# A change to a kernel

A Trainium2 kernel in raw Bass. Each change is traced through the code before it is run; then its result is given, and at the end why.

## The inputs

From the reference program:

~~~python
kernel_name = 'mk_decoder_postln_d1_seqx_r8_75a005'
~~~

The reference program's inputs, by name, type and shape:

~~~text
x: float32 [32, 64, 256]
ctx_2048: float32 [32, 64, 256]
L0_attn_Wq: float32 [256, 2048]
L0_attn_bq: float32 [2048]
L0_attn_Wc: float32 [256, 1]
L0_attn_bc: float32 [1]
L0_attn_Wk: float32 [256, 128]
L0_attn_bk: float32 [128]
L0_attn_Wv: float32 [256, 128]
L0_attn_bv: float32 [128]
L0_attn_Wlk: float32 [256, 2048]
L0_attn_blk: float32 [2048]
L0_attn_Wlv: float32 [256, 2048]
L0_attn_blv: float32 [2048]
L0_attn_qn_w: float32 [128]
L0_attn_kn_w: float32 [128]
L0_attn_sink_k: float32 [16, 128]
L0_attn_sink_v: float32 [16, 128]
L0_attn_Wo: float32 [2048, 256]
L0_attn_bo: float32 [256]
L0_xattn_Wh: float32 [2, 128, 128]
L0_xattn_wg_w: float32 [256, 256]
L0_xattn_wo_w: float32 [256, 256]
L0_xattn_gn_gamma: float32 [256]
L0_xattn_gn_beta: float32 [256]
L0_ffn_Wr: float32 [8, 256]
L0_ffn_Wg: float32 [8, 176, 256]
L0_ffn_Wu: float32 [8, 176, 256]
L0_ffn_Wd: float32 [8, 256, 176]
L0_ffn_Wsg: float32 [352, 256]
L0_ffn_Wsu: float32 [352, 256]
L0_ffn_Wsd: float32 [256, 352]
~~~

## The kernel

This version passes the check below. Parts that the changes do not touch are left out, as marked.

~~~python
from contextlib import ExitStack
import numpy as np
import concourse.bass as bass
from concourse import mybir
F32 = mybir.dt.float32
F32R = mybir.dt.float32r
BF16 = mybir.dt.bfloat16
U32 = mybir.dt.uint32
I32 = mybir.dt.int32
ALU = mybir.AluOpType
ACT = mybir.ActivationFunctionType
AX_X = mybir.AxisListType.X
P = 128
B, S, D = 32, 64, 256
TOK = B * S
TILES = TOK // P
KD = D // P
NH, HD = 16, 128
G = 4
ST = NH // G
STEPS = TILES * ST
GW = G * HD
BLK = 16
NC = S // BLK
NE_ = B * NC
# ... lines 26 to 31 left out
RH = D // HD
NE, EF, SF = 8, 176, 352
# ... lines 34 to 37 left out
CHUNKS = TILES // CH
CT = CH * P
PARTS = 3
# ... lines 41 to 47 stand in the diff
CW_BANKS = (4, 5, 6, 7, 0, 2, 1, 4)
EH = EF // 2
# ... lines 50 to 55 left out
XD = D + 2
# ... lines 57 to 64 left out
def wait(eng, sem, value):
    if not (isinstance(value, int) and value <= 0):
        eng.wait_ge(sem, value)
def carry(nc, stats):
    nc.vector.tensor_copy(stats[:, 101:102], stats[:, 0:1])
def program(nc, a, out, scratch):
    with ExitStack() as ctx:
        def sb(name, shape, dt=F32):
# ... lines 73 to 85 stand in the diff
            "rot_c": sb("rot_c", [P, 2, HD]),
            "rot_s": sb("rot_s", [P, 2, ROT]),
            "ckT": sb("ckT", [P, NE_]),
            "sink_rows": sb("sink_rows", [P, D]),
            "stats": sb("stats", [P, 128]),
            "w_parts": sb("w_parts", [P, CT], BF16),
            "wds_raw": sb("wds_raw", [P, 2, D]),
# ... lines 93 to 100 stand in the diff
        mem["routed_rows"] = routed_rows
        mem["cleared"] = ctx.enter_context(nc.semaphore("cleared"))
        mem["bo_loaded"] = ctx.enter_context(nc.semaphore("bo_loaded"))
        mem["sinks_placed"] = ctx.enter_context(nc.semaphore("sinks_placed"))
        mem["scattered"] = [ctx.enter_context(nc.semaphore(f"scattered{f}")) for f in range(CHUNKS)]
# ... lines 106 to 119 stand in the diff
def prologue(nc, a, scratch, mem, banks):
    w_split, wo, ident = mem["w_split"], mem["wo"], mem["ident"]
# ... lines 122 to 125 left out
    spare = arena[:, 8192:KEPT0]
    cw = mem["x1_flat"]
    late = arena[:, KEPT0:ARENA]
# ... lines 129 to 142 left out
    norm_w = late[:, 2240:2496].rearrange("p (k d) -> p k d", k=2)
    sink_vT = late[:, 2496:2512]
    blvT = late[:, 2512:2528]
    bv_c = late[:, 2528:2529]
    bc_b = late[:, 2529:2530]
    logit = late[:, 2530:2546]
    weight = late[:, 2546:2562]
    one = [late[:, 2562 + i:2563 + i] for i in range(6)]
    mask = late[:, 2568:2568 + G * NK]
# ... lines 152 to 158 stand in the diff
            mem["used"].append(handle.num)
            return handle
# ... lines 161 to 170 left out
        cw_ready, cw_by_act, cw_by_dve = sem("cw_ready"), sem("cw_by_act"), sem("cw_by_dve")
# ... lines 172 to 180 left out
        def _(sp):
            sp.dma_start(x_blk, a["x"].rearrange("(e r) d -> e r d", r=BLK)).then_inc(loaded_blk, 16)
            sp.dma_start(x_t, a["xT"].rearrange("(k p) n -> p k n", p=P)[:, :, 0:P]).then_inc(x_loaded, 16)
            sp.dma_start(wo[:, :, :], a["Wo"].rearrange("(h p) n -> p h n", p=P)).then_inc(loaded_wo, 16)
# ... lines 185 to 192 left out
            for g in range(ST):
                for i, name in enumerate(("bq", "blk")):
                    sp.dma_start(mem["qk_bias"][:, i, g * GW:(g + 1) * GW],
                                 a[name][:, g * GW:(g + 1) * GW].partition_broadcast(P)).then_inc(mem["bias_loaded"][min(g, 1)], 16)
# ... lines 197 to 202 stand in the diff
            act.dma_start(bc_b, a["bc"].partition_broadcast(P)).then_inc(loaded_blk, 16)
            for dst, src in ((sink_vT, a["sink_vT"]), (blvT, a["blvT"])):
                act.dma_start(dst, src).then_inc(loaded_sink, 16)
            act.dma_start(ident[:, :], a["ident"]).then_inc(ident_loaded, 16)
            act.dma_start(whT, a["WhT"].rearrange("h e d -> e h d")).then_inc(whT_loaded, 16)
            def high(i, k):
                src, hi, _ = halves_of(i, k)
                nc.scalar.activation(hi, src, ACT.Copy).then_inc(split_hi, 1)
# ... lines 211 to 218 stand in the diff
                             (wv6, a["Wv"].rearrange("(k p) n -> p k n", p=P)),
                             (bk_b, a["bk"].partition_broadcast(P)), (bv_c, a["bvT"])):
                act.dma_start(dst, src).then_inc(loaded_entry_w, 16)
            for dst, src in ((cos_e, a["cos_entry"]), (sin_e, a["sin_entry"]),
# ... lines 223 to 225 left out
                act.dma_start(dst, src).then_inc(loaded_const, 16)
# ... lines 227 to 233 left out
            nc.scalar.activation(entryT, banks[0][:, 0:KD * P].rearrange("p (k e) -> p k e", k=KD),
                                 ACT.Copy).then_inc(entryT_copied, 1)
            act.wait_ge(cv_raw, 1)
            nc.scalar.activation(cvT, banks[2][:, 0:P], ACT.Identity, bias=bv_c).then_inc(cvT_done, 1)
            for i in (0, 2):
                act.wait_ge(cw_ready, i + 1)
                nc.scalar.activation(cw[:, 2 * i * D:2 * (i + 1) * D], banks[CW_BANKS[i]][:, :], ACT.Copy,
                                     scale=0.5).then_inc(cw_by_act, 1)
# ... lines 242 to 244 left out
            for i in (4, 6, 7):
                act.wait_ge(cw_ready, i + 1)
                nc.scalar.activation(cw[:, 2 * i * D:2 * (i + 1) * D], banks[CW_BANKS[i]][:, :], ACT.Copy,
                                     scale=0.5).then_inc(cw_by_act, 1)
        @block.gpsimd
        def _(pool):
# ... lines 251 to 257 left out
            pool.dma_start(mem["sink_rows"][SINK0 + NH:SINK0 + SINKS, :], a["bo"]).then_inc(bo_loaded, 16)
# ... lines 259 to 261 left out
            nc.gpsimd.tensor_scalar(sink_l[:, SINK0:SINK0 + (lw + 1) * (NH - 1) + 1:lw + 1], sink_vT, 0.5, None,
                                    ALU.mult).then_inc(pool_own, 1)
            pool.wait_ge(pool_own, 5)
            nc.gpsimd.tensor_scalar(sink_l[:, lw - 1::lw], blvT, 0.5, None, ALU.mult).then_inc(sink_l_ready, 1)
# ... lines 266 to 270 left out
            nc.gpsimd.tensor_scalar(one[1], one[0], 1.0 / HD, RMS_EPS, ALU.mult, ALU.add).then_inc(pool_own, 1)
# ... lines 272 to 274 left out
        def _(dve):
# ... lines 276 to 286 left out
            nc.vector.tensor_scalar(logit, logit, one[3], None, ALU.subtract).then_inc(w_logits, 1)
# ... lines 288 to 292 left out
            for r in range(BLK):
                nc.vector.tensor_scalar(diag[:, r, :], ident[:, :], weight[:, r:r + 1], None, ALU.mult).then_inc(diag_ready, 1)
            def low(i, k):
                src, hi, lo = halves_of(i, k)
# ... lines 297 to 302 left out
            nc.vector.tensor_copy(mem["identb"][:, :], ident[:, :]).then_inc(identb_ready, 1)
# ... lines 304 to 336 left out
            nc.vector.tensor_tensor(rows, banks[3][SINK0:SINK0 + SINKS, 0:D], rows, ALU.add).then_inc(sink_rows_done, 1)
            for i in (1, 3, 5):
                dve.wait_ge(cw_ready, i + 1)
                nc.vector.tensor_scalar(cw[:, 2 * i * D:2 * (i + 1) * D], banks[CW_BANKS[i]][:, :], 0.5, None,
                                        ALU.mult).then_inc(cw_by_dve, 1)
# ... lines 342 to 347 left out
        def _(pe):
# ... lines 349 to 375 left out
            for i in range(NH // 2):
                if CW_BANKS[i] == 1:
                    pe.wait_ge(ck_sumsq, 1)
                if i == CW_AGAIN:
                    pe.wait_ge(cw_by_act, 1)
                nc.tensor.matmul(banks[CW_BANKS[i]][:, :], cvT, wo[:, 2 * i:2 * i + 2, :], start=True, stop=True).then_inc(cw_ready, 1)
            pe.wait_ge(sink_rows_done, 1)
            pe.wait_ge(ck_ready, 1)
            nc.tensor.transpose(banks[3][:, D:D + P], ck_rot, ident[:, :]).then_inc(ck_turned, 1)
            pe.wait_ge(cw_by_act, 2)
# ... lines 386 to 392 left out
def store_cw(eng, scratch, mem, half):
    to = scratch.rearrange("(b h c) n -> c b h n", h=NH, c=NC)
    cw = mem["x1_flat"].rearrange("p (h n) -> p h n", h=NH)
    cols = slice(half * NH // 2, (half + 1) * NH // 2)
    for c in range(NC):
        eng.dma_start(to[c, :, cols, :], cw[c::NC, cols, :]).then_inc(mem["cw_stored"], 16)
def attention(nc, a, scratch, mem, banks):
    cursor = [0]
    def carve(n):
        cursor[0] += n
        return mem["arena"][:, cursor[0] - n:cursor[0]]
    qk_b = carve(2 * GW)
    squares = carve(2 * GW)
    rot = [carve(2 * GW), carve(2 * GW)]
# ... lines 407 to 413 stand in the diff
    p_comp = carve(PC + NH)
    pcT = carve(P)
    cw_t = carve(D)
    x_t = carve(D).rearrange("p (k n) -> p k n", k=KD)
    x_res = carve(D)
    h_sb = carve(D)
    assert cursor[0] <= KEPT0
    cursor[0] = KEPT0
# ... lines 422 to 428 stand in the diff
    ss, inv = stats[:, 8:16], stats[:, 16:24]
    mx, sums, rsums = stats[:, 24:32], stats[:, 32:40], stats[:, 40:48]
    bn, mv, rstd, var_eps = stats[:, 48:54], stats[:, 54:56], stats[:, 56:57], stats[:, 57:58]
    ms = stats[:, 64:72]
    rms_eps, ln_eps = stats[:, 104:112], stats[:, 112:113]
    bank_q, bank_k, bank_v, bank_t0, bank_t1, bank_s, bank_p, bank_o = banks
    with ExitStack() as ctx:
        def sem(name):
            handle = ctx.enter_context(nc.semaphore(name))
            mem["used"].append(handle.num)
            return handle
# ... lines 440 to 443 left out
        q_turned, k_turned, qT_copied, kT_copied = sem("q_turned"), sem("k_turned"), sem("qT_copied"), sem("kT_copied")
        ck_placed, scored, maxed, s_shifted = sem("ck_placed"), sem("scored"), sem("maxed"), sem("s_shifted")
        exped, e_summed, e_recip, probs = sem("exped"), sem("e_summed"), sem("e_recip"), sem("probs")
        p_turned, pT_copied, ctx_ready, ctx_copied = sem("p_turned"), sem("pT_copied"), sem("ctx_ready"), sem("ctx_copied")
        x_loaded, res_loaded, cw_loaded = sem("x_loaded"), sem("res_loaded"), sem("cw_loaded")
        x_high, x_split = sem("x_high"), sem("x_split")
        pc_turned, pcT_copied, o_ready = sem("pc_turned"), sem("pcT_copied"), sem("o_ready")
# ... lines 451 to 456 stand in the diff
            return not isinstance(s0, int) or 0 <= s0 + g - lag < STEPS
        def tiles(eng, tile):
            tile(0, 0)
            tile(1, ST)
            with eng.Fori(2, TILES) as t:
                tile(t, t * ST)
            tile(TILES, STEPS)
        @block.sync
        def _(sp):
            xT = a["xT"].rearrange("(k p) (t n) -> t p k n", p=P, n=P)
            xr = a["x"].rearrange("(t p) d -> t p d", p=P)
            cwr = scratch.rearrange("(t r) n -> t r n", r=P)
            def at(view, t):
                return view[t] if isinstance(t, int) else view[bass.ds(t, 1)][0]
# ... lines 471 to 473 left out
            def rest(t):
                wait(sp, h_summed, t)
# ... lines 476 to 486 stand in the diff
            clear(0)
# ... lines 488 to 502 stand in the diff
                wait(pe, free, s)
                n = 0
                for k in range(KD):
                    for xs, part in ((x_hi, 0), (x_lo, 0), (x_hi, 1)):
                        last = nc.tensor.matmul(bank[:, :], xs[:, k, :], w_split[:, i, part, k, g * GW:(g + 1) * GW],
# ... lines 508 to 510 left out
            def tile(t, s0):
                for g in range(ST):
                    s = s0 + g
                    if isinstance(t, int) and t == 0 and g == 2:
# ... lines 515 to 537 stand in the diff
                            nc.tensor.matmul(bank_o[:, 0:D], pcT, cw_t, start=False, stop=False)
                            nc.tensor.matmul(bank_o[:, 0:D], sinkT[SINK0:SINK0 + SINKS, :],
                                             mem["sink_rows"][SINK0:SINK0 + SINKS, :], start=False,
                                             stop=True).then_inc(o_ready, 1)
                    if has(s0, g, 3):
# ... lines 543 to 549 left out
                        if g == 2:
                            nc.tensor.transpose(bank_p[0:PC + NH, 256:256 + P], p_comp, ident[:, :]).then_inc(pc_turned, 1)
                    if has(s0, g, 2):
                        wait(pe, s_shifted, s - 2)
                        wait(pe, kT_copied, s - 1)
                        wait(pe, qT_copied, s - 1)
# ... lines 556 to 567 left out
                    if has(s0, g, 3):
                        wait(pe, pT_copied, s - 2)
                        wait(pe, v_copied, s - 2)
                        wait(pe, qT_copied, min(s - 1, STEPS) if isinstance(s, int) else s - 1)
# ... lines 572 to 575 left out
                    if has(s0, g, 0):
# ... lines 577 to 582 left out
        def _(act):
            def tile(t, s0):
# ... lines 585 to 597 stand in the diff
                            wait(act, pc_turned, t)
                        wait(act, ctx_ready, s - 3)
                        if isinstance(t, int) and t == 0 and g == 3:
                            act.wait_ge(zeroed, 5)
                        src = bank_p[:, 0:256].rearrange("p (a q) -> p a q", a=2)
                        for hj in range(2):
                            for b in range(2):
                                last = nc.scalar.activation(pT[b * S:(b + 1) * S, hj::2, b * S:(b + 1) * S],
                                                            src[hj * S:(hj + 1) * S, :, b * S:(b + 1) * S], ACT.Copy)
                        last.then_inc(pT_copied, 1)
                        if g == 2:
                            wait(act, o_ready, t - 1)
                            for b in range(2):
                                nc.scalar.activation(pcT[b * PC:(b + 1) * PC, b * S:(b + 1) * S],
                                                     bank_p[0:PC, 256 + b * S:256 + (b + 1) * S], ACT.Copy)
                            nc.scalar.activation(sinkT[SINK0:SINK0 + NH, :], bank_p[PC:PC + NH, 256:256 + P],
                                                 ACT.Copy).then_inc(pcT_copied, 1)
                    if has(s0, g, 2):
                        wait(act, s_shifted, s - 1)
# ... lines 617 to 623 stand in the diff
                        wait(act, summed_sq, s)
# ... lines 625 to 630 stand in the diff
            nc.vector.memset(pT, 0.0).then_inc(zeroed, 1)
            nc.vector.memset(pcT, 0.0).then_inc(zeroed, 1)
            nc.vector.memset(sinkT[SINK0:P, :], 1.0).then_inc(zeroed, 1)
            def split(t):
# ... lines 635 to 638 left out
                nc.vector.tensor_tensor(x_lo, x_t, x_hi.bitcast(F32), ALU.subtract).then_inc(x_split, 1)
            def tile(t, s0):
                for g in range(ST):
# ... lines 642 to 651 left out
                        rr = heads(r, 2 * G)[:, :, 0:ROT]
                        nc.vector.tensor_tensor(rr, rr, heads(rot_part, 2 * G), ALU.add).then_inc(rotated, 1)
# ... lines 654 to 659 stand in the diff
                        wait(dve, h_stats, t)
                        carry(nc, stats)
                        nc.vector.bn_aggr(mv, bn).then_inc(h_mv, 1)
                    if has(s0, g, 2):
# ... lines 664 to 670 left out
                        nc.vector.tensor_tensor(shifted[:, :, S:NK], sc[:, :, S:NK], over(mx[:, G:2 * G], NC + 1),
                                                ALU.subtract).then_inc(s_shifted, 1)
# ... lines 673 to 680 left out
                    if has(s0, g, 2):
# ... lines 682 to 689 left out
                        nc.vector.tensor_tensor(heads(p_loc, G), e_sb[:, :, 0:S], over(rsums[:, 0:G], S), ALU.mult)
                        if gg == 0:
                            wait(dve, pc_turned, t)
                        nc.vector.tensor_tensor(p_comp[:, gg * G * NC:(gg + 1) * G * NC].rearrange("p (h c) -> p h c", h=G),
# ... lines 694 to 699 stand in the diff
                                                ALU.add).then_inc(k_biased, 1)
                        wait(dve, k_turned, s - 1)
                        wait(dve, q_biased, s + 1)
                        wait(dve, k_biased, s + 1)
                        nc.vector.tensor_tensor(
# ... lines 705 to 714 stand in the diff
        def _(pool):
            pool.dma_start(ctx_sink := p_comp[:, 0:NH], a["sink_kT"]).then_inc(sinks_placed, 16)
# ... lines 717 to 720 left out
            def tile(t, s0):
                for g in range(ST):
                    s = s0 + g
                    if has(s0, g, 1):
# ... lines 725 to 728 left out
                        src = qk_b.rearrange("p (i h d) -> p i h d", i=2, h=G)
# ... lines 730 to 745 left out
                        nc.gpsimd.tensor_tensor(r, r, over(inv, HD), ALU.mult).then_inc(normed, 1)
                    if g == ST - 1 and has(s0, 0, ST):
                        rsqrt_var(t - 1)
                    if has(s0, g, 1):
                        gg = (g + ST - 1) % ST
                        tt = t if g else t - 1
                        src = (ckT_at(tt)).rearrange("p (b c) -> p b c", b=2)
# ... lines 753 to 757 left out
            def rsqrt_var(t):
                wait(pool, h_mv, t + 1)
                nc.gpsimd.tensor_tensor(var_eps, mv[:, 1:2], ln_eps, ALU.add).then_inc(var_ready, 1)
                wait(pool, var_ready, t + 1)
                nc.gpsimd.tensor_tensor(rstd, var_eps, neg_half[:, 0:1], ALU.pow).then_inc(rstd_ready, 1)
            tiles(pool, tile)
def mixing(nc, a, mem, psum):
    arena, x1, ident = mem["arena"], mem["x1"], mem["ident"]
# ... lines 766 to 770 left out
    def carve(n):
        cursor[0] += n
        assert cursor[0] <= ARENA - 2 * TILES * D
        return low[:, cursor[0] - n:cursor[0]]
    gT = [carve(D) for _ in range(2)]
    cT = [carve(RING * D).rearrange("p (h n) -> p h n", h=RH) for _ in range(2)]
    gram, wh = mem["gram"], mem["wh"]
# ... lines 778 to 782 left out
    wd_raw = mem["wo"][0:EH, :, :]
    wds_raw = [mem["wds_raw"][:, 0, :], mem["wds_raw"][:, 1, :], mem["sink_rows"][:, :]]
    gu, wd, wds, _ = ffn_weights(mem)
    wo_w, gamma, beta, wr, before = ffn_small(mem)
    b_xg = [psum[:, i * 512:(i + 1) * 512] for i in range(2)]
    b_v = [psum[:, (2 + i) * 512:(2 + i) * 512 + D] for i in range(2)]
    b_s = psum[:, 6 * 512:7 * 512]
    with ExitStack() as ctx:
# ... lines 791 to 796 stand in the diff
        s_closed, decayed, mix_ready = sem("s_closed"), sem("decayed"), sem("mix_ready")
        raw_loaded, ffn_hi, ffn_lo, wd_loaded = mem["raw_loaded"], sem("ffn_hi"), sem("ffn_lo"), sem("wd_loaded")
        wd_hi_ready, wds_high, small_loaded = sem("wd_hi_ready"), sem("wds_high"), sem("small_loaded")
        block = ctx.enter_context(nc.Block())
        quarter = {t0 + q: (kind, q) for kind, t0 in (("gate", 0), ("down", 5), ("up", 10)) for q in range(4)}
        def buffer(t):
            return first_ctx(mem) if t == 0 else cT[t // RING % 2][:, :, t % RING * P:(t % RING + 1) * P]
        def quarter_of(kind, part, q):
# ... lines 805 to 807 left out
            v = raw if part is None else gu[:, int(kind == "up"), part]
            return v[:, q // 2, q % 2 * FALL // 2:(q % 2 + 1) * FALL // 2]
        @block.sync
        def _(sp):
            cTv = a["ctxT"].rearrange("(h p) n -> p h n", p=P)
            def load(t0, n):
                sp.dma_start(cT[t0 // RING % 2][:, :, t0 % RING * P:(t0 % RING + n) * P],
# ... lines 815 to 822 stand in the diff
            for i in range(SFT):
                sp.dma_start(wds_raw[i][0:srows(i), :], a["down"][NE * EF + i * P:NE * EF + i * P + srows(i), :]).then_inc(wds_loaded, 16)
            sp.wait_ge(v_ready, RING)
            load(2 * RING, RING)
# ... lines 827 to 829 left out
            sp.wait_ge(v_ready, 2 * RING)
            load(3 * RING, RING)
            sp.dma_start(decay[0:S, :], a["decay"]).then_inc(decay_loaded, 16)
            for dst, src in ((wo_w, a["wo_w"].rearrange("(k p) n -> p k n", p=P)), *[(gb[:, k:k + 1], a[name][:, k * P:(k + 1) * P].rearrange("o p -> p o"))
                               for gb, name in ((gamma, "gn_gamma"), (beta, "gn_beta")) for k in range(KD)], (wr, a["WrT"].rearrange("(k p) e -> p k e", p=P)),
                             (before, a["before"].partition_broadcast(P))):
                sp.dma_start(dst, src).then_inc(small_loaded, 16)
# ... lines 837 to 849 stand in the diff
                        pe.wait_ge(mem["ctx_loaded"], 16)
                    else:
                        pe.wait_ge(cT_loaded[t // RING % 2], 16 * (t // (2 * RING) + 1))
                    for h in range(RH):
                        last = nc.tensor.matmul(b_xg[i][:, D + h * P:D + (h + 1) * P], gram[:, h, :], buffer(t)[:, h, :],
# ... lines 855 to 860 stand in the diff
                    last.then_inc(v_ready, 1)
                if t > 0:
                    wait(pe, xg_copied, t)
                    for b in range(2):
                        for h in range(RH):
                            c = h * P + b * S
                            last = nc.tensor.matmul(b_s[0:S, h * S:(h + 1) * S], gT[1 - i][:, c:c + S], x1T[:, t - 1, c:c + S],
# ... lines 868 to 873 stand in the diff
            for t in range(TILES):
                kind, q = quarter.get(t, (None, 0))
                if kind in ("gate", "up"):
                    act.wait_ge(raw_loaded, 16 * KD * (1 if kind == "gate" else 2))
                    nc.scalar.activation(quarter_of(kind, 0, q), quarter_of(kind, None, q), ACT.Copy).then_inc(ffn_hi, 1)
                wait(act, xg_ready, t + 1)
                nc.scalar.activation(x1T[:, t, :], b_xg[t % 2][:, 0:D], ACT.Copy)
                wait(act, s_added, t - 1)
                nc.scalar.activation(gT[t % 2], b_xg[t % 2][:, D:2 * D], ACT.Copy).then_inc(xg_copied, 1)
# ... lines 883 to 887 left out
        def _(dve):
            nc.vector.memset(mixT, 0.0).then_inc(zeroed, 1)
            nc.vector.memset(zero, 0.0).then_inc(zeroed, 1)
            for t in range(TILES):
                wait(dve, v_ready, t + 1)
                nc.vector.tensor_copy(v_all[:, t, :], b_v[t % 2]).then_inc(v_stored, 1)
                kind, q = quarter.get(t, (None, 0))
                if kind == "down":
                    dve.wait_ge(wd_loaded, 32)
                    nc.vector.tensor_copy(quarter_of(kind, 0, q), quarter_of(kind, None, q)).then_inc(wd_hi_ready, 1)
                elif kind is not None:
                    dve.wait_ge(ffn_hi, q + 1 + 4 * (kind == "up"))
                    nc.vector.tensor_tensor(quarter_of(kind, 1, q), quarter_of(kind, None, q),
                                            quarter_of(kind, 0, q).bitcast(F32), ALU.subtract).then_inc(ffn_lo, 1)
            dve.wait_ge(s_closed, 1)
            dve.wait_ge(decay_loaded, 16)
            nc.vector.tensor_tensor(mix[0:S, :], b_s[0:S, 0:RH * S], decay[0:S, :], ALU.mult).then_inc(decayed, 1)
# ... lines 905 to 909 left out
            dve.wait_ge(v_stored, TILES)
# ... lines 911 to 930 left out
RING = 4
# ... lines 932 to 945 left out
def feed_forward(nc, a, mem, psum, out, routed_rows, y_rows, f32r):
    arena, x1, ident, stats = mem["arena"], mem["x1"], mem["ident"], mem["stats"]
    x1_row = mem["x1_row"]
# ... lines 949 to 954 left out
    def carve(n):
        cursor[0] += n
        assert cursor[0] <= FFN_KEPT0
        return low[:, cursor[0] - n:cursor[0]]
# ... lines 959 to 968 left out
    wo_w, gamma, beta, wr, before = ffn_small(mem)
# ... lines 970 to 982 left out
    wg = mem["wg"]
# ... lines 984 to 1035 left out
    with ExitStack() as ctx:
        def sem(name):
            return ctx.enter_context(nc.semaphore(name))
        o_ready, o_stats, o_mv, o_neg, o_var, o_rstd, o_bias = [sem("o_" + n) for n in ("ready", "stats", "mv", "neg", "var", "rstd", "bias")]
        n_ready, n_turned, n_scaled, wy_ready, mixed = [sem(n) for n in ("n_ready", "n_turned", "n_scaled", "wy_ready", "mixed")]
        gate_ready, gate_stored = sem("gate_ready"), sem("gate_stored")
        h_ready, h_stats, h_mv, h_neg, h_var, h_rstd, h_bias = [sem("h_" + n) for n in ("ready", "stats", "mv", "neg", "var", "rstd", "bias")]
# ... lines 1043 to 1056 left out
        first_in, both_in, t_stats, t_mv, t_neg, t_var, t_rstd, t_bias, t_normed, stored = [
            sem("t_" + n) for n in ("first_in", "both_in", "stats", "mv", "neg", "var", "rstd", "bias", "normed", "stored")]
# ... lines 1059 to 1062 left out
        def has(b):
            return 0 <= b < NBLK
        @block.sync
        def _(sp):
            def load(b):
                wait(sp, ys_ready, b - XS + 1)
                r = sp.value_load(row_of[0:1, b:b + 1], min_val=0, max_val=ROWS - P)
                sp.dma_start(xs[b % XS], routed_rows[bass.ds(r, P), :]).then_inc(xs_loaded[b % XS], 16)
# ... lines 1071 to 1085 left out
            for q in range(CHUNKS):
# ... lines 1087 to 1089 left out
                sp.dma_start(o[:, q * CH:(q + 1) * CH, :], four(x1, q)).then_inc(stored, 16)
            sp.wait_ge(stored, 16 * CHUNKS)
        @block.tensor
        def _(pe):
# ... lines 1094 to 1135 left out
            def count(f):
# ... lines 1137 to 1145 left out
                src = seen if f else zero[:, 0:NE]
# ... lines 1147 to 1317 left out
        def _(act):
# ... lines 1319 to 1321 left out
            def norm(src, dst, buffers):
                _, _, rstd, _, bias = buffers
# ... lines 1324 to 1338 left out
            def norm_x2(f):
                act.wait_ge(h_bias, f + 1)
                norm(lambda t: y[f % 2][:, t * D:(t + 1) * D], lambda t: x1[:, f * CH + t, :], norm_h).then_inc(x2_ready, 1)
            def copy_x2T(f):
# ... lines 1343 to 1348 left out
                nc.scalar.activation(x2T[f], b_f[f % 2], ACT.Copy).then_inc(x2T_copied, 1)
# ... lines 1350 to 1352 left out
            def raise_x2(f):
                act.wait_ge(x2T_copied, f + 1)
                wait(act, u_ready, SFT * f)
                nc.scalar.activation(x2_hi, x2T[f].rearrange("p (k n) -> p k n", k=KD), ACT.Copy).then_inc(high, 1)
# ... lines 1357 to 1361 left out
            def hid_up(f, i):
# ... lines 1363 to 1365 left out
                nc.scalar.activation(hid_hi[j % 2][0:n, :], hid[j % 2][0:n, :], ACT.Copy).then_inc(hid_high, 1)
# ... lines 1367 to 1412 left out
            def xs_high(b):
                act.wait_ge(xs_turned, b + 1)
                wait(act, gu_done, b - 1)
                nc.scalar.activation(xh[b % 2], b_x[b % 2].rearrange("p (k n) -> p k n", k=KD), ACT.Copy).then_inc(xh_ready, 1)
# ... lines 1417 to 1420 left out
            def h_high(b):
                act.wait_ge(h_turned, b + 1)
                wait(act, y_done, b - 1)
                nc.scalar.activation(hh[b % 2], b_h[b % 2], ACT.Copy).then_inc(hh_ready, 1)
            def keep(b):
                act.wait_ge(y_done, b + 1)
                if b >= YS:
                    act.wait_ge(y_sent[b % YS], 16 * (b // YS))
                nc.scalar.activation(ys[b % YS], b_y[b % 2], ACT.Identity, scale=xs[b % XS][:, D + 1:D + 2]).then_inc(ys_ready, 1)
# ... lines 1430 to 1442 left out
            for q in range(CHUNKS):
                act.wait_ge(t_bias, q + 1)
                norm(lambda t: x1[:, q * CH + t, :], lambda t: x1[:, q * CH + t, :], norm_o if q % 2 else norm_h).then_inc(t_normed, 1)
        @block.vector
        def _(dve):
# ... lines 1448 to 1456 left out
            def moments(srcs, buffers, stats_sem, mv_sem, neg_sem, n):
                mv, _, _, neg, _ = buffers
# ... lines 1459 to 1467 left out
                nc.vector.tensor_scalar(neg.unsqueeze(2), mv[:, :, 0:1], -1.0, None, ALU.mult).then_inc(neg_sem, 1)
# ... lines 1469 to 1473 left out
            def gate_n(f):
                dve.wait_ge(n_scaled, f + 1)
                dve.wait_ge(gate_stored, f + 1)
                nc.vector.tensor_tensor(turned[f % 2], turned[f % 2], gateT[:, f * CH * D:(f + 1) * CH * D], ALU.mult).then_inc(wy_ready, 1)
            def moments_h(f):
                dve.wait_ge(mixed, f + 1)
                dve.wait_ge(n_turned, f + 1)
                nc.vector.tensor_tensor(tok(y[f % 2]), tok(b_f[f % 2]), four(x1, f), ALU.add).then_inc(h_ready, 1)
# ... lines 1482 to 1660 left out
        def _(pool):
# ... lines 1662 to 1667 left out
            def rsqrt(buffers, eps, neg_sem, var_sem, rstd_sem, bias_sem, n):
                mv, ve, rstd, neg, bias = buffers
# ... lines 1670 to 1766 left out
    before = (np.arange(NE)[None] < np.arange(NE)[:, None]).astype(np.float32).reshape(1, -1)
# ... lines 1768 to 1770 left out
def kernel(**inputs):
# ... lines 1772 to 1801 left out
    scratch = nc.dram_tensor("cw_scratch", (NE_ * NH, D), F32, kind="Internal").ap()
# ... lines 1803 to 1805 left out
~~~

## The check

Each version is built for the chip and then run in the instruction-level simulator with its race detector on. The run must end, and the outputs must be finite and agree with the reference within bounds. A version can fail by a data race, a semaphore race, a deadlock, NaN or inf, wrong values, a read of memory that it has not written, or a refusal by the build. The simulator fills memory that was never written with NaN and refuses most reads of bytes that still belong to an earlier tile.

## Change 1, to the kernel above

~~~diff
--- before.py
+++ after.py
@@ -41,7 +41,7 @@
 RMS_EPS = 1e-6
 LN_EPS = 1e-5
 GN_EPS = 1e-3
-KEPT0 = 9728
+KEPT0 = 9600
 ARENA = KEPT0 + 2848
 SCALE = float(HD) ** -0.5
 CW_AGAIN = NH // 2 - 1
@@ -73,13 +73,9 @@
             return ctx.enter_context(nc.sbuf_tensor(name, shape, dt))
         mem = {
             "w_split": sb("w_split", [P, 3, 2, KD, NH * HD], F32R),
-            "wo": sb("wo", [P, NH, D]),
-            "x1_row": sb("x1", [P, TILES, XD]),
             "arena": sb("arena", [P, ARENA]),
             "x_parts": sb("x_parts", [P, 2, KD, P], F32R),
             "gram": sb("gram", [P, RH, HD]),
-            "wh": sb("wh", [P, RH, HD]),
-            "wg": sb("wg", [P, KD, D]),
             "ident": sb("ident", [P, P]),
             "identb": sb("identb", [P, P], BF16),
             "maskb": sb("maskb", [P, G * NK], BF16),
@@ -93,8 +89,7 @@
         }
         routed_rows = nc.dram_tensor("routed_rows", (ROWS, XD), F32, kind="Internal").ap()
         y_rows = nc.dram_tensor("y_rows", (2 * TOK + ROWS, D), F32, kind="Internal").ap()
-        mem["x1"] = mem["x1_row"][:, :, 0:D]
-        mem["x1_flat"] = mem["x1_row"][:, :, :].rearrange("p t d -> p (t d)")[:, 0:TILES * D]
+        mem["x1_rows"] = nc.dram_tensor("x1_rows", (TILES, P, D), F32, kind="Internal").ap()
         psum = ctx.enter_context(nc.psum_tensor("psum", [P, 8 * 512], F32))
         banks = [psum[:, i * 512:(i + 1) * 512] for i in range(8)]
         mem["used"] = []
@@ -106,14 +101,23 @@
         mem["first_sent"] = [[ctx.enter_context(nc.semaphore(f"first_sent{i}{t}")) for t in range(CH)] for i in range(2)]
         mem["y_sent"] = [ctx.enter_context(nc.semaphore(f"y_sent{i}")) for i in range(YS)]
         mem["cw_stored"] = ctx.enter_context(nc.semaphore("cw_stored"))
-        mem["wg_loaded"] = ctx.enter_context(nc.semaphore("wg_loaded"))
+        mem["x1_stored"] = ctx.enter_context(nc.semaphore("x1_stored"))
         mem["ctx_loaded"] = ctx.enter_context(nc.semaphore("ctx_loaded"))
         mem["raw_loaded"] = ctx.enter_context(nc.semaphore("raw_loaded"))
         mem["bias_loaded"] = [ctx.enter_context(nc.semaphore(f"bias_loaded{i}")) for i in range(2)]
         with nc.sbuf_tensor("qk_bias", [P, 2, NH * HD], F32) as qk_bias:
             mem["qk_bias"] = qk_bias
-            prologue(nc, a, scratch, mem, banks)
-            attention(nc, a, scratch, mem, banks)
+            with nc.sbuf_tensor("wo_raw", [P, NH, D], F32, side="right") as wo, \
+                    nc.sbuf_tensor("x_block", [P, TILES * D], F32, side="right") as x_block:
+                mem["wo"], mem["x1_flat"] = wo, x_block[:, :]
+                prologue(nc, a, scratch, mem, banks)
+            with nc.sbuf_tensor("wo_parts", [P, 2, NH, D], F32R, side="right") as wo_parts, \
+                    nc.sbuf_tensor("ctx_parts", [P, 2, GW], F32R, side="right") as ctx_parts:
+                mem["wo_parts"], mem["ctx_parts"] = wo_parts, ctx_parts
+                attention(nc, a, scratch, mem, banks)
+            for name, shape in (("wo", [P, NH, D]), ("x1_row", [P, TILES, XD]), ("wh", [P, RH, HD]), ("wg", [P, KD, D])):
+                mem[name] = ctx.enter_context(nc.sbuf_tensor(name, shape, F32, side="right"))
+            mem["x1"] = mem["x1_row"][:, :, 0:D]
             mixing(nc, a, mem, psum)
         with nc.sbuf_tensor("ffn_parts", [P, 2 * NH * HD], F32R) as ffn_parts:
             feed_forward(nc, a, mem, psum, out, routed_rows, y_rows, ffn_parts)
@@ -152,7 +156,7 @@
     lw = SINK0 + SINKS
     sink_l = spare[:, 0:NH * lw]
     x_t = first_ctx(mem)
-    whT = mem["wg"][:, 0, :].rearrange("p (h d) -> p h d", h=RH)
+    whT = late[:, 0:256].rearrange("p (h d) -> p h d", h=RH)
     with ExitStack() as ctx:
         def sem(name):
             handle = ctx.enter_context(nc.semaphore(name))
@@ -197,6 +201,9 @@
             sp.wait_ge(cw_by_act, NH // 8)
             sp.wait_ge(cw_by_dve, NH // 8)
             store_cw(sp, scratch, mem, 0)
+            sp.wait_ge(cw_by_act, 5)
+            sp.wait_ge(cw_by_dve, 3)
+            store_cw(sp, scratch, mem, 1)
         @block.scalar
         def _(act):
             act.dma_start(wc_b, a["Wc"].partition_broadcast(P)).then_inc(loaded_blk, 16)
@@ -211,8 +218,6 @@
             act.wait_ge(gram_ready, 1)
             nc.scalar.activation(mem["gram"][:, :, :], banks[2][:, 0:RH * HD].rearrange("p (h e) -> p h e", h=RH),
                                  ACT.Copy).then_inc(gram_copied, 1)
-            act.dma_start(mem["wh"][:, :, :], a["Wh"].rearrange("h d e -> d h e")).then_inc(mem["wg_loaded"], 16)
-            act.dma_start(mem["wg"][:, :, :], a["wg_w"].rearrange("(k p) n -> p k n", p=P)).then_inc(mem["wg_loaded"], 16)
             act.wait_ge(w_logits, 1)
             nc.scalar.activation(weight, logit, ACT.Exp).then_inc(w_exp, 1)
             for dst, src in ((wk6, a["Wk"].rearrange("(k p) n -> p k n", p=P)),
@@ -407,7 +412,6 @@
     rot_part = carve(2 * G * ROT)
     qT = carve(GW)
     v_sb = [carve(GW) for _ in range(ST)]
-    ctxT = carve(GW)
     shifted = heads(carve(G * NK), G)
     e_sb = heads(carve(G * NK), G)
     p_loc = carve(G * S)
@@ -422,7 +426,9 @@
     pT = carve(GW).rearrange("p (h q) -> p h q", h=G)
     kT = [carve(G * 2 * NK).rearrange("p (h b k) -> p h b k", h=G, b=2) for _ in range(ST)]
     sinkT = carve(P)
-    w_split, wo, x1, ident = mem["w_split"], mem["wo"], mem["x1"], mem["ident"]
+    w_split, ident = mem["w_split"], mem["ident"]
+    wo_hi, wo_lo = mem["wo_parts"][:, 0], mem["wo_parts"][:, 1]
+    ctx_hi, ctx_lo = mem["ctx_parts"][:, 0], mem["ctx_parts"][:, 1]
     x_hi, x_lo = mem["x_parts"][:, 0], mem["x_parts"][:, 1]
     stats = mem["stats"]
     neg_half = stats[:, 0:8]
@@ -451,6 +457,7 @@
         h_summed, h_stats, h_mv, rstd_ready, x1_ready = sem("h_summed"), sem("h_stats"), sem("h_mv"), sem("rstd_ready"), sem("x1_ready")
         var_ready = sem("var_ready")
         zeroed, sinks_placed = sem("zeroed"), mem["sinks_placed"]
+        wo_high, wo_split, ctx_split, x1_stored = sem("wo_high"), sem("wo_split"), sem("ctx_split"), mem["x1_stored"]
         bias_loaded = mem["bias_loaded"]
         block = ctx.enter_context(nc.Block())
         def has(s0, g, lag):
@@ -476,11 +483,14 @@
                 sp.dma_start(x_res, at(xr, t)).then_inc(res_loaded, 16)
                 wait(sp, o_ready, t)
                 sp.dma_start(cw_t, at(cwr, t)).then_inc(cw_loaded, 16)
+            def keep(t):
+                wait(sp, x1_ready, t)
+                dst = mem["x1_rows"][t - 1] if isinstance(t, int) else mem["x1_rows"][bass.ds(t - 1, 1)][0]
+                sp.dma_start(dst, h_sb).then_inc(x1_stored, 16)
             rows_of = mem["routed_rows"].rearrange("(t p r) d -> t p r d", p=P, r=8)
             nothing = mem["wds_raw"][:, :, :].rearrange("p i d -> p (i d)")[:, 0:XD].unsqueeze(1).to_broadcast([P, 8, XD])
             def clear(t):
                 sp.dma_start(at(rows_of, t), nothing).then_inc(mem["cleared"], 16)
-            store_cw(sp, scratch, mem, 1)
             tokens(1)
             sp.wait_ge(mem["cw_stored"], 16 * 2 * NC)
             rest(0)
@@ -488,15 +498,18 @@
             with sp.Fori(1, TILES - 1) as t:
                 tokens(t + 1)
                 rest(t)
+                keep(t)
                 clear(t)
             for t in range(TILES - 1, ROWS // (8 * P)):
                 clear(t)
             rest(TILES - 1)
+            keep(TILES - 1)
             sp.dma_start(first_ctx(mem), a["ctxT"].rearrange("(h p) n -> p h n", p=P)[:, :, 0:P]).then_inc(mem["ctx_loaded"], 16)
             sp.wait_ge(q_biased, STEPS)
             sp.wait_ge(k_biased, STEPS)
             for k in range(KD):
                 load_raw(sp, a, mem, "gateT", k)
+            keep(TILES)
         @block.tensor
         def _(pe):
             def project(s, g, i, bank, free, done):
@@ -515,23 +528,26 @@
                         keep_running(nc, mem, bank_o, 45)
                     if has(s0, g, 2):
                         wait(pe, normed, s - 1)
-                        wait(pe, ctx_copied, s - 3)
                         wait(pe, kT_copied, s - 2)
                         src = rot[g % 2]
-                        for j in range(G):
-                            last = nc.tensor.transpose(bank_t0[:, j * P:(j + 1) * P], src[:, j * HD:(j + 1) * HD], ident[:, :])
-                        last.then_inc(q_turned, 1)
                         for j in range(G):
                             last = nc.tensor.transpose(bank_t1[:, j * P:(j + 1) * P],
                                                        src[:, GW + j * HD:GW + (j + 1) * HD], ident[:, :])
                         last.then_inc(k_turned, 1)
+                        wait(pe, ctx_split, s - 3)
+                        for j in range(G):
+                            last = nc.tensor.transpose(bank_t0[:, j * P:(j + 1) * P], src[:, j * HD:(j + 1) * HD], ident[:, :])
+                        last.then_inc(q_turned, 1)
                     if has(s0, g, 4):
-                        wait(pe, ctx_copied, s - 3)
+                        wait(pe, ctx_split, s - 3)
+                        if isinstance(t, int) and t == 1:
+                            pe.wait_ge(wo_split, g + 1)
                         if g == 0:
                             wait(pe, h_summed, t - 1)
                         for j in range(G):
-                            nc.tensor.matmul(bank_o[:, 0:D], ctxT[:, j * P:(j + 1) * P], wo[:, g * G + j, :],
-                                             start=g == 0 and j == 0, stop=False)
+                            for m, (c, w) in enumerate(((ctx_hi, wo_hi), (ctx_hi, wo_lo), (ctx_lo, wo_hi))):
+                                nc.tensor.matmul(bank_o[:, 0:D], c[:, j * P:(j + 1) * P], w[:, g * G + j, :],
+                                                 start=g == 0 and j == 0 and m == 0, stop=False)
                         if g == ST - 1:
                             wait(pe, pcT_copied, t)
                             wait(pe, cw_loaded, t * 16)
@@ -585,13 +601,13 @@
                 for g in range(ST):
                     s = s0 + g
                     if has(s0, g, 2):
-                        wait(act, q_turned, s - 1)
+                        wait(act, k_turned, s - 1)
                         wait(act, scored, s - 2)
-                        nc.scalar.activation(qT, bank_t0[:, :], ACT.Copy).then_inc(qT_copied, 1)
-                        wait(act, k_turned, s - 1)
                         nc.scalar.activation(kT[(g + 2) % ST][:, :, :, 0:S],
                                              bank_t1[:, :].rearrange("p (h b k) -> p h b k", h=G, b=2),
                                              ACT.Copy).then_inc(kT_copied, 1)
+                        wait(act, q_turned, s - 1)
+                        nc.scalar.activation(qT, bank_t0[:, :], ACT.Copy).then_inc(qT_copied, 1)
                     if has(s0, g, 3):
                         wait(act, p_turned, s - 2)
                         if g == 2:
@@ -617,7 +633,7 @@
                         nc.scalar.activation(e_sb, shifted, ACT.Exp, scale=SCALE).then_inc(exped, 1)
                     if has(s0, g, 3):
                         wait(act, ctx_ready, s - 2)
-                        nc.scalar.activation(ctxT, bank_t0[:, :], ACT.Copy, scale=0.5).then_inc(ctx_copied, 1)
+                        nc.scalar.activation(ctx_hi, bank_t0[:, :], ACT.Copy, scale=0.5).then_inc(ctx_copied, 1)
                     if has(s0, g, 0):
                         wait(act, q_biased, s + 1)
                         wait(act, k_biased, s + 1)
@@ -625,6 +641,11 @@
                         nc.scalar.activation(squares, qk_b, ACT.Square).then_inc(squared, 1)
                         wait(act, v_proj, s + 1)
                         nc.scalar.activation(v_sb[g], bank_v[:, :], ACT.Copy).then_inc(v_copied, 1)
+                        if isinstance(t, int) and t == 0:
+                            if g == 0:
+                                act.wait_ge(mem["cw_stored"], 16 * 2 * NC)
+                            nc.scalar.activation(wo_hi[:, g * G:(g + 1) * G, :], wo_lo[:, g * G:(g + 1) * G, :].bitcast(F32),
+                                                 ACT.Copy).then_inc(wo_high, 1)
             tiles(act, tile)
         @block.vector
         def _(dve):
@@ -654,6 +675,7 @@
                     if g == ST - 1 and has(s0, 0, ST):
                         wait(dve, o_ready, t)
                         wait(dve, res_loaded, t * 16)
+                        wait(dve, x1_stored, (t - 1) * 16)
                         nc.vector.tensor_tensor(h_sb, bank_o[:, 0:D], x_res, ALU.add).then_inc(h_summed, 1)
                         wait(dve, h_summed, t)
                         nc.vector.bn_stats(bn, h_sb).then_inc(h_stats, 1)
@@ -694,6 +716,10 @@
                                                 e_sb[:, :, S:S + NC], over(rsums[:, G:2 * G], NC), ALU.mult)
                         nc.vector.tensor_tensor(p_comp[:, PC + gg * G:PC + (gg + 1) * G].unsqueeze(2), e_sb[:, :, NK - 1:NK],
                                                 rsums[:, G:2 * G].unsqueeze(2), ALU.mult).then_inc(probs, 1)
+                    if has(s0, g, 3):
+                        wait(dve, ctx_copied, s - 2)
+                        nc.vector.scalar_tensor_tensor(out=ctx_lo, in0=bank_t0[:, :], scalar=0.5, in1=ctx_hi.bitcast(F32),
+                                                       op0=ALU.mult, op1=ALU.subtract).then_inc(ctx_split, 1)
                     if has(s0, g, 0):
                         wait(dve, k_proj, s + 1)
                         nc.vector.tensor_tensor(qk_b[:, GW:2 * GW], bank_k[:, :], mem["qk_bias"][:, 1, g * GW:(g + 1) * GW],
@@ -705,10 +731,13 @@
                             rot[g % 2].rearrange("p (i h d) -> p i h d", i=2, h=G),
                             qk_b.rearrange("p (i h d) -> p i h d", i=2, h=G),
                             mem["rot_c"][:, :, :].unsqueeze(2).to_broadcast([P, 2, G, HD]), ALU.mult).then_inc(cos_part, 1)
+                        if isinstance(t, int) and t == 0:
+                            dve.wait_ge(wo_high, g + 1)
+                            nc.vector.tensor_tensor(wo_lo[:, g * G:(g + 1) * G, :], wo_lo[:, g * G:(g + 1) * G, :].bitcast(F32),
+                                                    wo_hi[:, g * G:(g + 1) * G, :].bitcast(F32), ALU.subtract).then_inc(wo_split, 1)
                     if g == ST - 1 and has(s0, 0, ST):
                         wait(dve, rstd_ready, t)
-                        dst = x1[:, t - 1, :] if isinstance(t, int) else x1[:, bass.ds(t - 1, 1), :].squeeze(1)
-                        nc.vector.tensor_scalar(dst, h_sb, mv[:, 0:1], rstd, ALU.subtract, ALU.mult).then_inc(x1_ready, 1)
+                        nc.vector.tensor_scalar(h_sb, h_sb, mv[:, 0:1], rstd, ALU.subtract, ALU.mult).then_inc(x1_ready, 1)
             tiles(dve, tile)
             wait(dve, x1_ready, TILES)
         @block.gpsimd
@@ -791,6 +820,8 @@
         def sem(name):
             return ctx.enter_context(nc.semaphore(name))
         cT_loaded = [sem(f"cT_loaded{i}") for i in range(2)]
+        x1_loaded = [sem(f"x1_loaded{q}") for q in range(TILES // RING)]
+        wh_loaded, wg_loaded = sem("wh_loaded"), sem("wg_loaded")
         xg_ready, v_ready, xg_copied, v_stored = sem("xg_ready"), sem("v_ready"), sem("xg_copied"), sem("v_stored")
         s_added = sem("s_added")
         decay_loaded, zeroed, wds_loaded = sem("decay_loaded"), sem("mix_zeroed"), sem("wds_loaded")
@@ -815,8 +846,16 @@
                              cTv[:, :, t0 * P:(t0 + n) * P]).then_inc(cT_loaded[t0 // RING % 2], 16)
             def down(f0, f1):
                 sp.dma_start(wd_raw[:, f0:f1, :], a["down"][f0 * EH:f1 * EH, :].rearrange("(f p) n -> p f n", p=EH)).then_inc(wd_loaded, 16)
+            sp.dma_start(wh[:, :, :], a["Wh"].rearrange("h d e -> d h e")).then_inc(wh_loaded, 16)
             load(1, RING - 1)
-            load(RING, RING)
+            for q in range(TILES // RING):
+                if q == TILES // RING - 1:
+                    sp.wait_ge(mem["x1_stored"], 16 * TILES)
+                sp.dma_start(x1[:, q * RING:(q + 1) * RING, :],
+                             mem["x1_rows"][q * RING:(q + 1) * RING].rearrange("t p d -> p t d")).then_inc(x1_loaded[q], 16)
+                if q == 0:
+                    load(RING, RING)
+            sp.dma_start(mem["wg"][:, :, :], a["wg_w"].rearrange("(k p) n -> p k n", p=P)).then_inc(wg_loaded, 16)
             down(0, NE)
             down(NE, 2 * NE)
             sp.wait_ge(mem["cleared"], 16 * (ROWS // (8 * P)))
@@ -837,13 +876,14 @@
             sp.wait_ge(small_loaded, 16 * 7)
         @block.tensor
         def _(pe):
-            pe.wait_ge(mem["wg_loaded"], 32)
             pe.wait_ge(zeroed, 2)
             nc.tensor.matmul(b_s[0:S, 0:RH * S], zero[:, 0:S], zero[:, 0:RH * S], start=True, stop=False)
             for t in range(TILES + 1):
                 i = t % 2
                 if t < TILES:
                     wait(pe, xg_copied, t - 1)
+                    if t % RING == 0:
+                        pe.wait_ge(x1_loaded[t // RING], 16)
                     for k in range(KD):
                         nc.tensor.transpose(b_xg[i][:, k * P:(k + 1) * P], x1[:, t, k * P:(k + 1) * P], ident[:, :])
                     if t == 0:
@@ -855,6 +895,8 @@
                                                 start=True, stop=True)
                     last.then_inc(xg_ready, 1)
                     wait(pe, v_stored, t - 1)
+                    if t == 0:
+                        pe.wait_ge(wh_loaded, 16)
                     for h in range(RH):
                         last = nc.tensor.matmul(b_v[i][:, h * HD:(h + 1) * HD], buffer(t)[:, h, :], wh[:, h, :],
                                                 start=True, stop=True)
@@ -868,6 +910,7 @@
                                                     start=False, stop=False)
                     last.then_inc(s_added, 1)
             nc.tensor.matmul(b_s[0:S, 0:RH * S], zero[:, 0:S], zero[:, 0:RH * S], start=False, stop=True).then_inc(s_closed, 1)
+            pe.wait_ge(wg_loaded, 16)
             keep_running(nc, mem, psum[:, 4 * 512:5 * 512], 60)
         @block.scalar
         def _(act):
~~~

### Trace

1. Hunks in order.
- KEPT0 goes 9728 to 9600, so ARENA is 12448.
- wo, x1, wh and wg leave the permanent set. x1_rows is a new DRAM tensor.
- Right-side scopes: wo_raw and x_block in the prologue, wo_parts and ctx_parts in attention, then wo, x1_row, wh and wg.
- whT moves to late[:, 0:256].
- Both store_cw halves now run in the prologue. The wh/wg loads leave it.
- Attention drops ctxT and adds ctx_hi/lo, wo_hi/lo and four semaphore names. SP gains keep(t).
- PE turns K before Q and runs three matmuls per head. ACT copies K before Q and writes ctx_hi and wo_hi. DVE makes ctx_lo and wo_lo and normalises h_sb in place.
- Mixing reloads x1 in quarters and loads wh and wg under new semaphores.

2. Who writes wo_lo before `activation(wo_hi[...], wo_lo[...].bitcast(F32))`? wo_raw is 16*256*4 = 16384 bytes and x_block is 16384. From the right edge R, wo_raw takes [R-16384, R) and x_block [R-32768, R-16384). wo_parts takes all 32768: part 0 (hi) lies on x_block and part 1 (lo) on wo_raw. The raw Wo is therefore already in wo_lo. Writing wo_hi overwrites cw, and ACT first does `act.wait_ge(mem["cw_stored"], 16 * 2 * NC)` = 128, the full total of 8 DMAs. Closed.

3. Are the prologue counts for half 1 reachable? ACT increments cw_by_act for i = 0, 2, 4, 6, 7, which makes 5. DVE increments for 1, 3, 5, which makes 3. Both waits are met.

4. Space, in bytes. w_split 98304, arena 49792, x_parts 2048, gram 1024, ident 512, identb 256, maskb 552 (NK taken as 69), rot_c 1024, ckT 512, sink_rows 1024, stats 512, wds_raw 2048, qk_bias 16384. With ROT 64, rot_s is 512; with CH 4, w_parts is 1024. These make 175528. Attention adds 32768 + 4096 = 36864, giving 212392. The usable space is about 208 KiB. The definitions of ROT and CH are left out, but the old carve bound limits ROT: 9208 + 8*ROT <= 9728. The new peak is only 384 above the old one. It fits on these values.

5. Carve in attention: 8696 + 8*64 = 9208 <= 9600. The last carve, h_sb, covers columns 8952 to 9207, x_res 8696 to 8951 and x_t 8440 to 8695.

6. whT in late: the other names in late's low columns are in left-out lines. The printed entry weight loads come after `act.wait_ge(gram_ready, 1)`, so they would not overwrite it early. Nothing more can be concluded.

7. bank_t0 at a middle step s = 20. PE waits ctx_split 17 before the Q transposes. DVE gave 17 in iteration 19, after ctx_copied 17. ACT copies Q after q_turned 19. PE's context matmuls wait for qT_copied 19, ACT copies ctx_hi at ctx_ready 18, and DVE then reads the bank and gives ctx_split 18. PE's next write to that bank waits for 18. No two engines overlap there. `scalar_tensor_tensor` has one PSUM input and one SBUF input, which is legal.

8. ctx_hi reuse: PE's lag-4 matmuls precede its lag-3 matmuls in iteration 20. Matmuls complete in program order, and ACT overwrites only after ctx_ready 18. ctx_lo follows through ctx_copied. Closed.

9. Can the new waits form a cycle? In tile 0, DVE waits wo_high g+1, which ACT gives after v_copied, and v_proj comes from the PE projection. PE waits wo_split 1..4 in tile 1, after DVE gave them in tile 0. keep(t) waits x1_ready t from the end of tile t; DVE waits x1_stored (t-1)*16, which is keep(t-1). At t=1 the value is 0 and is skipped; at t=16 it is 240. No cycle is visible.

10. Are the x1_rows read back safely? DVE's wait for 240 inside attention covers rows 0..14, hence quarters 0..2. SP waits 256 before quarter 3. Each quarter has its own semaphore, and PE waits 16 at t = 0, 4, 8, 12. wh and wg each have a PE wait. The DRAM read-after-write is closed.

11. Who waits for the last keep to finish *reading* h_sb? `keep(TILES)` is SP's last instruction in attention: it waits x1_ready 16 and issues `sp.dma_start(dst, h_sb)`. DVE ends with `wait(dve, x1_ready, TILES)`, before that store completes. Nobody in attention waits x1_stored 256. In mixing it is waited only at q == 3, after wh, load(1, 3), three quarters and load(4, 4) are issued. A block end does not wait for an SP DMA in flight such as this store; ctx_loaded and raw_loaded are likewise waited only in mixing.

12. Does mixing write columns 8952..9207 before that wait takes effect? Its carve bound is ARENA - 2*TILES*D = 4256, so 8192 of the arena's 12448 columns appear kept for x1T and v_all, 4096 each.
- If low starts at 0, the upper array spans 8352..12447. Its tile 2 is 8864..9119 and tile 3 is 9120..9375, and both meet h_sb. Tiles 2 and 3 of x1T or v_all need x1_loaded[0] and cT_loaded, never x1_stored 256.
- If low starts at 8192, h_sb is low 760..1015. gT takes 256..767 and cT[0] starts at 768, so context tiles 0 and 1 of its first half lie on h_sb, and load(1, 3) writes tile 1 at once.
The lines that define low are left out, but both natural layouts collide.

13. Could issue order close it? The store and the quarter-0 load are both issued from SP. The Trainium skill, on DMA queues, says completion is not FIFO per issuing engine, and its ordering rule is the completion semaphore. An x1_loaded[0] of 16 therefore does not show that the store has finished reading h_sb. Before the change the last tile's x1 was written by DVE directly, with no such DMA.

14. Weighing: the splits, bank handoffs and counts hold. The fault found is the in-flight store of the last h_sb against mixing's reuse of the arena, an unordered read and write. It rests on a layout only partly printed, so some chance of passing remains. The forecast is a data race on SBUF entering mixing.

Verdict before the run: it fails with a data race (chance of passing: 45 in 100).

### Result

The version read memory that it had not written, or went out of bounds.

~~~text
RuntimeError: Attempt to read data for sbuf tensor wo_parts (id: 23) accessed memory that's potentially conflicting with
  - wo_raw (line 110, 
~~~

## Trying a fix

The message, cut after "(line 110,", says that a read through `wo_parts` meets bytes last owned by `wo_raw`. From the right edge, `wo_raw` takes 16384 bytes and `x_block` the next 16384; `wo_parts` later takes all 32768, so its part 1 lies on `wo_raw`. The first read of `wo_parts` is ACT's `activation(wo_hi[...], wo_lo[...].bitcast(F32))` in tile 0, and nothing has written `wo_lo` through `wo_parts`. Step 2 closed this because the bytes matched, but the owner had changed. The new line `with nc.sbuf_tensor("wo_parts", ...)`, opened after the prologue, set it off. The raw Wo must be written through the tensor that is read. Opening `wo_parts` around both phases supplies that without another DMA, semaphore or byte. No other printed right-side tensor takes over data this way.

~~~diff
--- before.py
+++ after.py
@@ -108,12 +108,12 @@
         with nc.sbuf_tensor("qk_bias", [P, 2, NH * HD], F32) as qk_bias:
             mem["qk_bias"] = qk_bias
-            with nc.sbuf_tensor("wo_raw", [P, NH, D], F32, side="right") as wo, \
-                    nc.sbuf_tensor("x_block", [P, TILES * D], F32, side="right") as x_block:
-                mem["wo"], mem["x1_flat"] = wo, x_block[:, :]
+            with nc.sbuf_tensor("wo_parts", [P, 2, NH, D], F32R, side="right") as wo_parts:
+                mem["wo_parts"] = wo_parts
+                mem["wo"] = wo_parts[:, 1].bitcast(F32)
+                mem["x1_flat"] = wo_parts[:, 0].bitcast(F32).rearrange("p h d -> p (h d)")
                 prologue(nc, a, scratch, mem, banks)
-            with nc.sbuf_tensor("wo_parts", [P, 2, NH, D], F32R, side="right") as wo_parts, \
-                    nc.sbuf_tensor("ctx_parts", [P, 2, GW], F32R, side="right") as ctx_parts:
-                mem["wo_parts"], mem["ctx_parts"] = wo_parts, ctx_parts
-                attention(nc, a, scratch, mem, banks)
+                with nc.sbuf_tensor("ctx_parts", [P, 2, GW], F32R, side="right") as ctx_parts:
+                    mem["ctx_parts"] = ctx_parts
+                    attention(nc, a, scratch, mem, banks)
             for name, shape in (("wo", [P, NH, D]), ("x1_row", [P, TILES, XD]), ("wh", [P, RH, HD]), ("wg", [P, KD, D])):
                 mem[name] = ctx.enter_context(nc.sbuf_tensor(name, shape, F32, side="right"))
~~~

The Wo load now writes part 1 of `wo_parts` itself, so ACT reads owned bytes; cw lies in part 0, which ACT overwrites only after `cw_stored` 128. The prologue still holds 32768 bytes and attention 36864. Risks are the build's treatment of F32 writes in an F32R tensor, a left-out use of `wo` that needs a handle, and the race of step 11, weakened because within a ring the later load's writes follow the store's reads. Chance of passing: 70 in 100.

The patched version was refused by the build.

~~~text
DOES NOT COMPILE: [INTERNAL_ERROR] [NCC_INLA001] Unhandled exception with message: === BIR verification failed ===
Reason: Instruction output is consumed by FP32r matmult I-668 but is not rounded to FP32r
Instruction: I-52
Opcode: DMACopy
Instruction Source: (DMACopy: I-52)Source Kernel "kernel:"File "kernel.py",line 186
Output index: 0
Argument AP:
Access Pattern: [[8192,128],[1,4096]]
Offset: 0
Memory Location: {wo_parts}@SB<0,196576>(128x32768)#Internal DebugInfo: <wo_parts||[128, 2, 16, 256]>
~~~

### A second try, on top of the first

The first fault is gone, but the patch fell short: aliasing through one tensor is what the build refuses. I-52, at line 186, offset 0 and 4096 elements, is the prologue's first DMA, likely into part 0 through `x1_flat`. It writes float32 unrounded into `wo_parts`, whose bytes FP32r matmul I-668 reads. The later `wo_hi` overwrite does not excuse it, and the Wo load into part 1 is the same slip. The load of raw Wo may not write `wo_parts` unrounded, so raw Wo needs F32 storage. Keeping another 16384 bytes would exceed the limit of about 208 KiB. Arena columns 0 to 4095 are `qk_b`, `squares` and both `rot`, first written in tile 0 once DVE biases the projections. SP can reload Wo there, ACT and DVE splitting it before their tiles. The separate prologue tensors return.

~~~diff
--- before.py
+++ after.py
@@ -108,12 +108,12 @@
         with nc.sbuf_tensor("qk_bias", [P, 2, NH * HD], F32) as qk_bias:
             mem["qk_bias"] = qk_bias
-            with nc.sbuf_tensor("wo_parts", [P, 2, NH, D], F32R, side="right") as wo_parts:
-                mem["wo_parts"] = wo_parts
-                mem["wo"] = wo_parts[:, 1].bitcast(F32)
-                mem["x1_flat"] = wo_parts[:, 0].bitcast(F32).rearrange("p h d -> p (h d)")
+            with nc.sbuf_tensor("wo_raw", [P, NH, D], F32, side="right") as wo, \
+                    nc.sbuf_tensor("x_block", [P, TILES * D], F32, side="right") as x_block:
+                mem["wo"], mem["x1_flat"] = wo, x_block[:, :]
                 prologue(nc, a, scratch, mem, banks)
-                with nc.sbuf_tensor("ctx_parts", [P, 2, GW], F32R, side="right") as ctx_parts:
-                    mem["ctx_parts"] = ctx_parts
-                    attention(nc, a, scratch, mem, banks)
+            with nc.sbuf_tensor("wo_parts", [P, 2, NH, D], F32R, side="right") as wo_parts, \
+                    nc.sbuf_tensor("ctx_parts", [P, 2, GW], F32R, side="right") as ctx_parts:
+                mem["wo_parts"], mem["ctx_parts"] = wo_parts, ctx_parts
+                attention(nc, a, scratch, mem, banks)
             for name, shape in (("wo", [P, NH, D]), ("x1_row", [P, TILES, XD]), ("wh", [P, RH, HD]), ("wg", [P, KD, D])):
                 mem[name] = ctx.enter_context(nc.sbuf_tensor(name, shape, F32, side="right"))
@@ -459,4 +459,6 @@
         zeroed, sinks_placed = sem("zeroed"), mem["sinks_placed"]
         wo_high, wo_split, ctx_split, x1_stored = sem("wo_high"), sem("wo_split"), sem("ctx_split"), mem["x1_stored"]
+        wo_loaded = sem("wo_loaded")
+        wo_raw = mem["arena"][:, 0:NH * D].rearrange("p (h n) -> p h n", h=NH)
         bias_loaded = mem["bias_loaded"]
         block = ctx.enter_context(nc.Block())
@@ -492,4 +494,5 @@
             def clear(t):
                 sp.dma_start(at(rows_of, t), nothing).then_inc(mem["cleared"], 16)
+            sp.dma_start(wo_raw, a["Wo"].rearrange("(h p) n -> p h n", p=P)).then_inc(wo_loaded, 16)
             tokens(1)
             sp.wait_ge(mem["cw_stored"], 16 * 2 * NC)
@@ -642,9 +645,9 @@
                         wait(act, v_proj, s + 1)
                         nc.scalar.activation(v_sb[g], bank_v[:, :], ACT.Copy).then_inc(v_copied, 1)
-                        if isinstance(t, int) and t == 0:
-                            if g == 0:
-                                act.wait_ge(mem["cw_stored"], 16 * 2 * NC)
-                            nc.scalar.activation(wo_hi[:, g * G:(g + 1) * G, :], wo_lo[:, g * G:(g + 1) * G, :].bitcast(F32),
-                                                 ACT.Copy).then_inc(wo_high, 1)
+            act.wait_ge(wo_loaded, 16)
+            act.wait_ge(mem["cw_stored"], 16 * 2 * NC)
+            for g in range(ST):
+                nc.scalar.activation(wo_hi[:, g * G:(g + 1) * G, :], wo_raw[:, g * G:(g + 1) * G, :],
+                                     ACT.Copy).then_inc(wo_high, 1)
             tiles(act, tile)
         @block.vector
@@ -732,11 +735,13 @@
                             qk_b.rearrange("p (i h d) -> p i h d", i=2, h=G),
                             mem["rot_c"][:, :, :].unsqueeze(2).to_broadcast([P, 2, G, HD]), ALU.mult).then_inc(cos_part, 1)
-                        if isinstance(t, int) and t == 0:
-                            dve.wait_ge(wo_high, g + 1)
-                            nc.vector.tensor_tensor(wo_lo[:, g * G:(g + 1) * G, :], wo_lo[:, g * G:(g + 1) * G, :].bitcast(F32),
-                                                    wo_hi[:, g * G:(g + 1) * G, :].bitcast(F32), ALU.subtract).then_inc(wo_split, 1)
                     if g == ST - 1 and has(s0, 0, ST):
                         wait(dve, rstd_ready, t)
                         nc.vector.tensor_scalar(h_sb, h_sb, mv[:, 0:1], rstd, ALU.subtract, ALU.mult).then_inc(x1_ready, 1)
+            dve.wait_ge(wo_loaded, 16)
+            for g in range(ST):
+                dve.wait_ge(wo_high, g + 1)
+                nc.vector.tensor_tensor(wo_lo[:, g * G:(g + 1) * G, :], wo_raw[:, g * G:(g + 1) * G, :],
+                                        wo_hi[:, g * G:(g + 1) * G, :].bitcast(F32), ALU.subtract).then_inc(wo_split, 1)
+            dve.wait_ge(wo_split, ST)
             tiles(dve, tile)
             wait(dve, x1_ready, TILES)
~~~

Every write of `wo_parts` now has an F32R output, and ACT and DVE read Wo from an F32 tensor loaded through `wo_loaded`. DVE waits `wo_high` and `wo_split` 4 before tile 0, so the staged columns are reused only after both have read them. Space is unchanged; one semaphore is added. Risks are a left-out early arena writer, memory that the prologue's end leaves in use, and the `h_sb` handoff of step 11. Chance of passing: 72 in 100.

The patched version passed the check.

The run confirms that the reload and early split satisfy both checks and give right values; the patched version was not run on a chip. The patch cures the fault. It gives up the splits inside tile 0 and adds a second Wo load: ACT starts tile 0 only after that load, `cw_stored` and its four copies into `wo_hi`, and DVE only after all four splits. The second try's "The first fault is gone" was not shown when it was written: the build refused the first patch, so that patch never reached the simulator. What the build refused was the unrounded write, not aliasing as such. That DVE's bias is the first writer of `qk_b` guessed at left-out lines.

## Why change 1 failed

Two rules decide the runs. The stated check refuses most reads of bytes that still belong to an earlier tensor, whatever the address holds. Before the change the attention matmuls read `wo` under the one permanent handle that the prologue's load had written, so ownership never passed.

The second rule comes from the build: a DMA from a kernel input, such as I-52, whose output an FP32r matmul consumes has to be rounded to FP32r, and the rounded `wo_hi` write that comes later in the same bytes did not lift the refusal. A tensor that an FP32r matmul reads therefore cannot also take, under its own name, an unrounded F32 load such as I-52 in this build, even with the writes ordered.

On a chip the first version would likely read the right weights at this place: the prologue matmuls consumed `wo`, their results gate the cw stores, and ACT waits for 16 * 2 * 4 = 128 on `cw_stored` before its first copy. No chip run is shown.

The trace in hindsight. Step 2 went wrong. It asked who writes `wo_lo`, found by address that "The raw Wo is therefore already in wo_lo", and wrote "Closed". It took matching addresses for ownership.

Steps 11 to 14 made the last `keep(TILES)` store the main fault. The patched version keeps that store and its waits and passed with the race detector on. Step 12's "both natural layouts collide" rested on guessed starts of `low`. Step 13 set aside an order that does exist: within one ring, a later packet's write comes after an earlier packet's read. The store and the loads are both issued from SP over 128 partitions, so each would use all 16 engines. An `x1_loaded[0]` of 16 would then show that the store has read `h_sb`. Completion being not FIFO concerns writes and whole transfers, not this read.

The counts of 128, 5 and 3, and the `h_sb` columns 8952 to 9207 with ROT 64, hold on recount.

To carry over. When a change lays a new SBUF tensor over a released one to inherit its contents, check under which handle the first read is made: this checker refuses most reads through the new name before a write through it, even if the address and the order are right. If the new tensor is F32R and FP32r matmuls read it, check also its writes for an output that is not rounded to FP32r, such as the DMA I-52 here.
